# A change to a kernel

A Trainium2 kernel in raw Bass for eight cores. Each change is traced through the code before it is run; then its result is given, and at the end why.

## The inputs

From the reference program:

~~~python
kernel_name = 'mk_seq_preln_d2_jaxref_r8_fe4e90'
~~~

The reference program's inputs, by name, type and shape, before any split over the cores:

~~~text
L0_attn_hidden_states: float32 [4, 512, 256]
L0_attn_Wq: float32 [256, 2048]
L0_attn_Wk: float32 [256, 2048]
L0_attn_Wv: float32 [256, 2048]
L0_attn_conv_q: float32 [2048, 4]
L0_attn_conv_k: float32 [2048, 4]
L0_attn_conv_v: float32 [2048, 4]
L0_attn_Wf1: float32 [256, 128]
L0_attn_Wf2: float32 [128, 128]
L0_attn_Wb: float32 [256, 16]
L0_attn_A_log: float32 [16]
L0_attn_dt_bias: float32 [128]
L0_attn_Wg: float32 [256, 2048]
L0_attn_bg: float32 [2048]
L0_attn_norm_w: float32 [128]
L0_attn_Wo: float32 [2048, 256]
L0_ffn_router_w: float32 [256, 8]
L0_ffn_gate_w: float32 [8, 256, 256]
L0_ffn_up_w: float32 [8, 256, 256]
L0_ffn_down_w: float32 [8, 256, 256]
L0_ffn_shared_gate_w: float32 [256, 256]
L0_ffn_shared_up_w: float32 [256, 256]
L0_ffn_shared_down_w: float32 [256, 256]
L1_attn_Wq: float32 [256, 256]
L1_attn_bq: float32 [256]
L1_attn_Wk: float32 [256, 256]
L1_attn_bk: float32 [256]
L1_attn_Wv: float32 [256, 256]
L1_attn_bv: float32 [256]
L1_attn_Wo: float32 [256, 256]
L1_attn_bo: float32 [256]
L1_attn_slopes: float32 [16]
L1_ffn_positions: int32 [2, 128]
L1_ffn_ln1_w: float32 [256]
L1_ffn_ln2_w: float32 [256]
L1_ffn_q_w: float32 [3072, 256]
L1_ffn_kv_w: float32 [4160, 256]
L1_ffn_o_w: float32 [256, 2048]
L1_ffn_gate_w: float32 [16, 256]
L1_ffn_w1: float32 [16, 352, 256]
L1_ffn_w2: float32 [16, 256, 176]
L1_ffn_sh_gu_w: float32 [704, 256]
L1_ffn_sh_down_w: float32 [256, 352]
~~~

## The kernel

This version passes the check below. Parts that the changes do not touch are left out, as marked.

~~~python
from contextlib import ExitStack
import numpy as np
from concourse import mybir
P = 128
F32 = mybir.dt.float32
BF16 = mybir.dt.bfloat16
I32 = mybir.dt.int32
ALU = mybir.AluOpType
ACT = mybir.ActivationFunctionType
AX_X = mybir.AxisListType.X
B, T, D = 4, 512, 256
CORES = 8
PAIR = CORES // B
TPB = T // P
KC = D // P
# ... lines 16 to 18 left out
H = 16
BANK = 512
DH = 128
NG = 8
TAPS = 4
LEVELS = 7
HALF = P // 2
SMALL = 5
NEAR = 1 << SMALL
NEARS = P // NEAR
SLOTS = 4
GROUPS = H // SLOTS
CELLS = SLOTS * TPB
WIDE = SLOTS * T
# ... lines 33 to 35 left out
SLOT = 32
# ... lines 37 to 40 left out
    def sb(name, shape, dt=F32):
        return ctx.enter_context(nc.sbuf_tensor(name, shape, dt))
    def ps(name, shape):
        return ctx.enter_context(nc.psum_tensor(name, shape, F32))
    def sem(name):
        return ctx.enter_context(nc.semaphore(name))
# ... lines 47 to 51 left out
        sb, ps, sem = pools(nc, ctx)
# ... lines 53 to 64 left out
def norm_block(nc, tag, X, XT, ident, eps, rms_weight=None, kept=None, rows_out=None, rms_eps=None,
               prefetch=None):
# ... lines 67 to 69 left out
        sb, ps, sem = pools(nc, ctx)
# ... lines 71 to 74 left out
        scale = sb(tag + "scale", [P, tiles])
# ... lines 76 to 82 left out
        bank = [ps(f"{tag}bank{t}", [P, KC, P]) for t in range(tiles)]
# ... lines 84 to 90 left out
        w_loaded = sem(tag + "w_loaded")
# ... lines 92 to 172 left out
        sb, ps, sem = pools(nc, ctx)
# ... lines 174 to 191 left out
        sb, ps, sem = pools(nc, ctx)
        self.W = sb("W", [P, 4, KC, SLOTS * DH])
# ... lines 194 to 197 left out
        self.near_eye = sb("near_eye", [P, NEAR])
        self.const_loaded = sem("const_loaded")
        self.w_loaded = sem("a_w_loaded")
# ... lines 201 to 222 left out
        self.tiles, self.written = tiles, written
        self.place = {x: n for n, (x, _) in enumerate(order)}
        self.taken = [t for _, t in order]
    def tile(self, x):
        return self.tiles[self.place[x] % len(self.tiles)]
    def free(self, x):
        n = self.place[x] - len(self.tiles)
        return self.taken[n] if n >= 0 else (self.written, 0)
    def full(self, x):
        return self.written, self.place[x] + 1
def delta_block(nc, X, XT, beta, ident, decay_dram, w, dw, gw):
    PRE = 3 * SLOTS
    NL = LEVELS + 2
    LOWER, UPPER = slice(0, HALF), slice(HALF, P)
    EIGHT = CELLS // 2
    with ExitStack() as ctx:
        sb, ps, sem = pools(nc, ctx)
        W, cw, nw, bg = gw.W, gw.cw, gw.nw, gw.bg
        mask, near_eye = gw.mask, gw.near_eye
        wo = sb("wo", [P, SLOTS, D])
        vkq = [sb(nm, [P, WIDE]) for nm in ("VT", "KT", "QT")]
        VT, KT, QT = vkq
        gate = sb("gate", [P, CELLS, DH])
        bv = sb("bv", [P, CELLS, DH])
# ... lines 247 to 256 stand in the diff
        BY = sb("BY", [P, CELLS, HALF])
        Tm = sb("Tm", [P, CELLS, HALF])
        R = sb("R", [P, CELLS, P])
        Aqk = sb("Aqk", [P, CELLS, P])
        S = [sb(f"S{j}", [P, SLOTS, DH]) for j in range(2)]
# ... lines 262 to 271 left out
        brk = sb("brk", [P, CELLS])
        cc = sb("cc", [P, CELLS])
# ... lines 274 to 283 left out
        bankY = ps("bankY", [P, BANK])
        bankD = ps("bankD", [P, BANK])
        bankT = ps("bankT", [P, BANK])
        bankZ = ps("bankZ", [P, BANK])
        P_written, Q_written, Y_written = sem("P_written"), sem("Q_written"), sem("Y_written")
        D_written, T_written, Z_written = sem("D_written"), sem("T_written"), sem("Z_written")
        const_loaded, w_loaded, g_loaded = gw.const_loaded, gw.w_loaded, gw.g_loaded
# ... lines 291 to 303 left out
        const_set, zero_set = sem("const_set"), sem("zero_set")
# ... lines 305 to 310 left out
        squared = sem("squared")
# ... lines 312 to 322 stand in the diff
        ysq_ready = sem("ysq_ready")
# ... lines 324 to 354 left out
            return order + [out(GROUPS - 1, TPB - 2), out(GROUPS - 1, TPB - 1)]
# ... lines 356 to 372 stand in the diff
        def d_units():
# ... lines 374 to 380 stand in the diff
        def t_units():
# ... lines 382 to 388 stand in the diff
            return order
        def z_units():
# ... lines 391 to 393 left out
            for g in range(GROUPS):
# ... lines 395 to 400 stand in the diff
        QU = Units(bankQ, Q_written, q_units())
        YU = Units([bankY], Y_written, y_units())
        DU = Units([bankD], D_written, d_units())
        TU = Units([bankT], T_written, t_units())
        ZU = Units([bankZ], Z_written, z_units())
# ... lines 406 to 412 left out
        def upper(ap, s):
            return ap.rearrange("p i (n two s) -> p i n two s", two=2, s=s)[:, :, :, 1, :]
        def lower(ap, s):
            return ap.rearrange("p i (n two s) -> p i n two s", two=2, s=s)[:, :, :, 0, :]
        def flat(ap):
            return ap.rearrange("p a b -> p (a b)")
        def near(j):
            return slice(NEAR * j, NEAR * (j + 1))
        def cells(bank, n):
            return bank.rearrange("p (i n) -> p i n", n=n)
# ... lines 423 to 426 left out
        def groups(body):
            for grp in range(GROUPS):
# ... lines 429 to 434 stand in the diff
            return 16 * SLOTS * (len(range(k % 2, NL, 2)) * grp + k // 2 + 1)
        @block.sync
        def _(sp):
# ... lines 438 to 440 left out
            sp.wait_ge(lev_ready, LEVELS + 1)
            sp.dma_start(decay_dram[LEVELS], pref).then_inc(lev_stored, 16)
# ... lines 443 to 474 left out
        def _(pool):
# ... lines 476 to 485 left out
            for k in range(LEVELS):
# ... lines 487 to 494 left out
                then(nc.gpsimd.tensor_tensor(sv[:, :, 0, :], sv[:, :, 0, :],
                                             pv[:, :, 1, s - 1:s].broadcast_to([P, nb, s]), ALU.mult))
# ... lines 497 to 519 stand in the diff
                then(nc.gpsimd.tensor_scalar(ss[:, v], sq[:, v], 1e-6, None, ALU.add))
                then(nc.gpsimd.tensor_tensor(rr[:, v], ss[:, v], mhalf[:, :], ALU.pow))
                if which == 0:
                    bt = flat(beta[:, SLOTS * grp:SLOTS * (grp + 1), :])
                    if grp == 0:
                        pool.wait_ge(d_act, 5)
                    then(nc.gpsimd.tensor_tensor(brk[:, :], rr[:, v], bt, ALU.mult))
                    nc.gpsimd.tensor_tensor(cc[:, :], brk[:, :], rr[:, v], ALU.mult).then_inc(norm_ready, 1)
                else:
                    then(nc.gpsimd.tensor_scalar(rq[:, :], rr[:, v], float(DH) ** -0.5, None, ALU.mult))
                    then(nc.gpsimd.tensor_scalar(rq2[:, :], rq[:, :], 1.0 / DH, None, ALU.mult))
                    nc.gpsimd.tensor_tensor(rq2[:, :], rq2[:, :], rq[:, :], ALU.mult).then_inc(norm_ready, 1)
            def scale_y(c, grp):
# ... lines 533 to 538 left out
                nc.gpsimd.tensor_tensor(y1[c % 2][:, :, :], y1[c % 2][:, :, :],
                                        yscale[:, c, :].unsqueeze(2).broadcast_to([P, SLOTS, DH]),
                                        ALU.mult).then_inc(y_scaled, 1)
# ... lines 542 to 552 stand in the diff
                for k in (*range(4, LEVELS), LEVELS + 1, LEVELS):
                    scale(k, grp)
                pool.wait_ge(norm_ready, 2 * (grp + 1))
# ... lines 556 to 562 left out
        def _(act):
            act.wait_ge(const_loaded, 16 * gw.CONSTS)
            def tap(n, g):
                k, b = divmod(n, SLOTS)
                x = ("proj", g, n)
                act.wait_ge(*PU.full(x))
                nc.scalar.activation(vkq[k][:, b * T:(b + 1) * T], PU.tile(x)[:, :], ACT.Copy,
                                     scale=cw[:, k, SLOTS * g + b, TAPS - 1:TAPS]).then_inc(tap_done, 1)
            def silu(n, g):
                k, b = divmod(n, SLOTS)
                act.wait_ge(conv_step, (TAPS - 1) * (PRE * g + n + 1))
                v = vkq[k][:, b * T:(b + 1) * T]
                nc.scalar.activation(v, v, ACT.Silu).then_inc(silu_done, 1)
# ... lines 576 to 600 left out
            def take_y(grp, c):
# ... lines 602 to 605 left out
                nc.scalar.activation(flat(yT[c % 2][:, :, :]), bankZ[:, :], ACT.Copy,
                                     scale=nw[:, 0:1]).then_inc(yT_ready, 1)
            def body(grp, more):
                def squares(m):
                    units = norm_units(m)
                    x = ("norm", grp, m)
                    act.wait_ge(*units.full(x))
# ... lines 613 to 616 left out
                def silu_gates(b):
# ... lines 618 to 623 stand in the diff
                    i = slice(EIGHT * h, EIGHT * (h + 1))
                    bank = QU.tile(x)[:, :].rearrange("p (i w n) -> p w i n", i=EIGHT, w=2)
# ... lines 626 to 629 left out
                def take_far(b):
# ... lines 631 to 633 left out
                    bank = QU.tile(x)[LOWER, :].rearrange("p (i w n) -> p w i n", i=TPB, w=2)
                    nc.scalar.activation(BY[LOWER, i, :], bank[:, 0], ACT.Copy)
                    nc.scalar.activation(Aqk[LOWER, i, UPPER], bank[:, 1], ACT.Copy).then_inc(far_pairs_ready, 1)
# ... lines 637 to 639 left out
                for m in range(2 * SLOTS):
                    squares(m)
                    if grp and m == 0:
# ... lines 643 to 669 stand in the diff
                act.wait_ge(*TU.full(("join", grp)))
                for j in (0, 2):
                    last = nc.scalar.activation(R[near(j), :, near(j + 1)], cells(bankT[near(j), :], NEAR), ACT.Copy,
                                                scale=-1.0)
# ... lines 674 to 717 left out
        @block.tensor
# ... lines 719 to 731 stand in the diff
                for b in range(SLOTS):
                    last = nc.tensor.transpose(bankZ[:, b * P:(b + 1) * P], y1[c % 2][:, b, :], ident[:, :])
                last.then_inc(Z_written, 1)
            def y_out(grp, c):
                x = ("out", grp, c)
                pe.wait_ge(yT_ready, TPB * grp + c + 1)
                pe.wait_ge(*PU.free(x))
# ... lines 739 to 756 left out
            pe.wait_ge(zero_set, 4)
# ... lines 758 to 770 stand in the diff
                    x = ("norm", grp, m)
                    pe.wait_ge(silu_done, PRE * grp + SLOTS * (1 + which) + b + 1)
                    pe.wait_ge(*units.free(x))
                    for i in range(4):
                        t = 4 * b + i
                        last = nc.tensor.transpose(units.tile(x)[:, i * P:(i + 1) * P],
                                                   (KT, QT)[which][:, t * P:(t + 1) * P], ident[:, :])
                    last.then_inc(units.written, 1)
                def turn_values(b):
                    x = ("vt", grp, b)
                    pe.wait_ge(*PU.free(x))
                    for i in range(4):
                        t = 4 * b + i
                        last = nc.tensor.transpose(PU.tile(x)[:, i * P:(i + 1) * P], VT[:, t * P:(t + 1) * P],
                                                   ident[:, :])
                    last.then_inc(P_written, 1)
                def tokens(t, j):
                    return slice(t * P + NEAR * j, t * P + NEAR * (j + 1))
                def diagonal():
                    x = ("diag", grp)
                    pe.wait_ge(silu_done, PRE * (grp + 1))
                    pe.wait_ge(*QU.free(x))
                    for t in range(CELLS):
                        for j in range(NEARS):
# ... lines 795 to 813 stand in the diff
                    pe.wait_ge(q_scaled, LEVELS * grp + SMALL + 1)
                    pe.wait_ge(*QU.free(x))
                    for i in range(EIGHT):
                        t = EIGHT * h + i
                        for rows_ in (LOWER, UPPER):
                            of = t * P + rows_.start
                            out = QU.tile(x)[rows_, i * HALF:(i + 1) * HALF]
                            last = mm(out.rearrange("p (w n) -> p w n", w=2), KQ[SMALL % 2][:, 0, of:of + HALF],
                                      KQ[SMALL % 2][:, :, of + NEAR:of + HALF])
                    last.then_inc(Q_written, 1)
                def far_pairs(b):
                    x = ("far", grp, b)
                    pe.wait_ge(scaled, NL * grp + LEVELS)
                    pe.wait_ge(q_scaled, LEVELS * (grp + 1))
                    pe.wait_ge(*QU.free(x))
                    for i in range(TPB):
                        of = (TPB * b + i) * P
                        out = QU.tile(x)[LOWER, i * P:(i + 1) * P]
# ... lines 832 to 875 stand in the diff
                    last.then_inc(D_written, 1)
                    pe.wait_ge(*TU.free(("join", grp)))
# ... lines 878 to 881 left out
                    last.then_inc(T_written, 1)
                def far_a(h):
                    pe.wait_ge(far_pairs_ready, SLOTS * grp + 2 * (h + 1))
                    pe.wait_ge(tm_spread, grp + 1)
                    pe.wait_ge(tm_joined, grp + 1)
                    pe.wait_ge(*YU.free(("far", grp, h)))
                    for i in range(EIGHT):
                        t = EIGHT * h + i
                        last = mm(bankY[UPPER, i * HALF:(i + 1) * HALF], BY[LOWER, t, :], Tm[LOWER, t, :])
# ... lines 891 to 897 stand in the diff
                        t = EIGHT * h + i
                        last = mm(bankT[LOWER, i * HALF:(i + 1) * HALF], BY[UPPER, t, :], R[UPPER, t, UPPER])
                    last.then_inc(T_written, 1)
                def turn_keys(b):
                    x = ("kt", grp, b)
                    pe.wait_ge(scaled, NL * grp + LEVELS + 1)
                    pe.wait_ge(*PU.free(x))
# ... lines 905 to 908 left out
                    last.then_inc(P_written, 1)
# ... lines 910 to 949 stand in the diff
                join_b()
# ... lines 951 to 1015 left out
            y_out(GROUPS - 1, TPB - 1)
# ... lines 1017 to 1024 stand in the diff
            dve.wait_ge(const_loaded, 16 * gw.CONSTS)
# ... lines 1026 to 1071 left out
            def body(grp, more):
                dve.wait_ge(g_loaded, 32 * (grp + 1))
                def add_gates(b):
                    units = gate_units(b)
                    x = ("gate", grp, b)
                    dve.wait_ge(*units.full(x))
                    nc.vector.tensor_tensor(chunk_of(gate[:, :, :], b), cells(units.tile(x)[:, :], DH),
                                            cells(bg[:, :], DH), ALU.add).then_inc(gate_added, 1)
                def scale_q(k):
                    dve.wait_ge(dec_loaded[k % 2], loads_of(grp, k))
# ... lines 1082 to 1129 stand in the diff
                add_gates(0)
                if grp:
                    scale_q(0)
                add_gates(1)
# ... lines 1134 to 1167 stand in the diff
                    nc.vector.tensor_tensor(BY[UPPER, i, :], cells(bankY[UPPER, :], HALF),
                                            cc[UPPER, i].unsqueeze(2).broadcast_to([HALF, EIGHT, HALF]),
                                            ALU.mult).then_inc(far_y_ready, 1)
                dve.wait_ge(gate_done, TPB * (grp + 1))
                dve.wait_ge(scaled, NL * (grp + 1))
# ... lines 1173 to 1220 left out
        sb, ps, sem = pools(nc, ctx)
# ... lines 1222 to 1300 left out
        sb, ps, sem = pools(nc, ctx)
        self.gate_up, self.down = gate_up, down
        self.experts, self.width = gate_up.shape[0], gate_up.shape[2]
# ... lines 1304 to 1316 left out
def experts_block(nc, tag, X, XT, shared, router, ew, ident, kept=None, rows=None, prefetch=None, store=None):
# ... lines 1318 to 1327 left out
        sb, ps, sem = pools(nc, ctx)
# ... lines 1329 to 1338 left out
            scale, shift = (sb(tag + x, [P, tiles]) for x in ("scale", "shift"))
# ... lines 1340 to 1493 left out
        sb, ps, sem = pools(nc, ctx)
# ... lines 1495 to 1498 left out
        self.bv, self.bo = (sb("c_b" + x, [P, D]) for x in "vo")
# ... lines 1500 to 1525 left out
    R = 6
# ... lines 1527 to 1537 left out
        sb, ps, sem = pools(nc, ctx)
# ... lines 1539 to 1550 left out
        oraw, wide = whole[0:2], whole[2]
# ... lines 1552 to 1807 left out
        sb, ps, sem = pools(nc, ctx)
        self.w, self.consts = w, consts
        self.W = [sb(f"l_W{j}", [P, 3, KC, SLOTS * NOPE]) for j in range(self.BUFFERS)]
# ... lines 1811 to 1814 left out
        self.w_loaded = [sem(f"l_w_loaded{j}") for j in range(self.BUFFERS)]
# ... lines 1816 to 1818 left out
        for k, (nm, first) in enumerate((("q_wT", 0), ("kv_wT", 0), ("kv_wT", H * NOPE))):
# ... lines 1820 to 1830 left out
        for grp in range(1, self.BUFFERS):
# ... lines 1832 to 1850 left out
        sb, ps, sem = pools(nc, ctx)
        W, wo, pick, mask = lw.W, lw.wo, lw.pick, lw.mask
        mask_loaded, pick_loaded, w_loaded, wo_loaded = lw.mask_loaded, lw.pick_loaded, lw.w_loaded, lw.wo_loaded
# ... lines 1854 to 1895 left out
            def project(x):
                kind, i = x
                bank = use(x)
                grp, a = divmod(i, TPB if kind == "v" else SLOTS)
                if a == 0:
                    pe.wait_ge(w_loaded[grp % WB], 48 * (grp // WB + 1))
                m = W[grp % WB]
                for c in range(KC):
                    flags = {"start": c == 0, "stop": c == KC - 1}
                    if kind == "q":
                        last = nc.tensor.matmul(bank[:, 0:QW], m[:, 0, c, a * NOPE:(a + 1) * NOPE],
                                                XT_own[:, c, :], **flags)
                    elif kind == "k":
                        last = nc.tensor.matmul(bank[:, :], m[:, 1, c, a * NOPE:(a + 1) * NOPE],
                                                XT[:, c, :], **flags)
                    else:
                        last = nc.tensor.matmul(bank[:, :], XT[:, c, a * P:(a + 1) * P], m[:, 2, c, :], **flags)
                last.then_inc(p_written, 1)
# ... lines 1914 to 2065 left out
def network(nc, w, consts, decay_dram, qk_dram, out):
    with ExitStack() as ctx:
        sb, ps, sem = pools(nc, ctx)
        X = sb("X", [P, TPB, D])
        XT = sb("XT", [P, KC, T])
# ... lines 2071 to 2084 left out
        with ExitStack() as part:
            ew = ExpertWeights(nc, part, "e0_", w["L0_ffn_gate_up"], w["L0_ffn_down"])
            kept = [part.enter_context(nc.sbuf_tensor("kept_" + x, [P, TPB], F32)) for x in ("scale", "shift")]
# ... lines 2088 to 2120 left out
    near_eye = (p[:, None] % NEAR == np.arange(NEAR)[None, :]).astype(np.float32)
# ... lines 2122 to 2159 left out
    wide = np.zeros((H, SLOT, D), x["L1_attn_Wo"].dtype)
# ... lines 2161 to 2180 left out
    for core in range(CORES):
# ... lines 2182 to 2196 left out
    for core in range(CORES):
# ... lines 2198 to 2201 left out
~~~

## The check

Each version is built for the chip and then run in the instruction-level simulator with its race detector on. The run must end, and the outputs must be finite and agree with the reference within bounds. A version can fail by a data race, a semaphore race, a deadlock, NaN or inf, wrong values, a read of memory that it has not written, or a refusal by the build. The simulator fills memory that was never written with NaN and refuses most reads of bytes that still belong to an earlier tile. The race detector takes semaphore waits and drains, with what follows from them, as order. Queue order serves between TensorE's matmuls and transposes, except in the row-tile case below; on another engine it does not order a compute instruction's write after an earlier compute instruction's read, whatever the distance. It also counts as data races, when nothing orders them, two engines on one PSUM bank and 32-partition quadrant, reads included; two matmuls from different row tiles of one tiling mode into one bank and quadrant; and two Pool instructions in which different Q7 cores both read or both write the same 16 partitions, the cores being counted from each operand's start partition. A wait on an engine's compute instruction covers its earlier compute instructions. Most reads of SBUF or PSUM bytes last written under another tensor's name are refused, padding included.

## Change 1, to the kernel above

~~~diff
--- before.py
+++ after.py
@@ -247,10 +247,12 @@
         ktm = sb("ktm", [P, CELLS, DH])
         dec = sb("dec", [P, 2, WIDE])
         KQ = [sb(f"KQ{j}", [P, 2, WIDE]) for j in range(2)]
-        KQP = sb("KQP", [P, 2, WIDE])
+        KQP = KQ[1]
         Bc = [sb(f"Bc{l}", [P, CELLS, NEAR]) for l in range(SMALL)]
+        Qd = sb("Qd", [P, CELLS, P])
+        LL = sb("LL", [P, SMALL, CELLS, NEAR])
         Aqc = sb("Aqc", [P, CELLS, NEAR])
-        Tc = sb("Tc", [P, CELLS, NEAR])
+        Tc = LL[:, SMALL - 1, :, :]
         Rc = sb("Rc", [P, CELLS, NEAR])
         Ysb = sb("Ysb", [P, CELLS, NEAR])
         B5 = sb("B5", [P, CELLS, NEAR])
@@ -312,11 +314,14 @@
         scaled, q_scaled, q_last = sem("scaled"), sem("q_scaled"), sem("q_last")
         norm_ready = sem("norm_ready")
         bv_ready, ktm_ready = sem("bv_ready"), sem("ktm_ready")
-        diag_ready, pairs_ready = sem("diag_ready"), sem("pairs_ready")
+        diag_ready, pairs_ready, b_ready = sem("diag_ready"), sem("pairs_ready"), sem("b_ready")
+        b_turned, b_scaled, pairs_taken = sem("b_turned"), sem("b_scaled"), sem("pairs_taken")
+        L_taken, p_taken = sem("L_taken"), sem("p_taken")
         near_pairs_ready, far_pairs_ready = sem("near_pairs_ready"), sem("far_pairs_ready")
-        y_ready, far_y_ready = sem("y_ready"), sem("far_y_ready")
-        T_ready, R_ready = sem("T_ready"), sem("R_ready")
-        aqk_spread, tm_spread, r_spread = sem("aqk_spread"), sem("tm_spread"), sem("r_spread")
+        join_y_ready, far_y_ready = sem("join_y_ready"), sem("far_y_ready")
+        Q_turned, R_ready = sem("Q_turned"), sem("R_ready")
+        aqk_spread, tm_spread, R_spread = sem("aqk_spread"), sem("tm_spread"), sem("R_spread")
+        Q_spread, R_cleared = sem("Q_spread"), sem("R_cleared")
         tm_joined, r_joined, r_whole = sem("tm_joined"), sem("r_joined"), sem("r_whole")
         R1_ready, U_ready, S_ready = sem("R1_ready"), sem("U_ready"), sem("S_ready")
         y_gated = sem("y_gated")
@@ -356,17 +361,20 @@
         def q_units():
             order = []
             for g in range(GROUPS):
+                order += [(("pairs", g, l), (pairs_taken, SMALL * g + l + 1)) for l in range(SMALL)]
                 order += [(("diag", g), (diag_ready, g + 1))]
-                order += [(("pairs", g, l), (pairs_ready, SMALL * g + l + 1)) for l in range(SMALL)]
                 order += [(("near", g, h), (near_pairs_ready, 2 * g + h + 1)) for h in range(2)]
                 order += [(("far", g, b), (far_pairs_ready, SLOTS * g + b + 1)) for b in range(SLOTS)]
                 order += [(("s", g, c), (S_ready, (TPB - 1) * g + c + 1)) for c in range(TPB - 1)]
             return order
+        def product(g, l, h, q):
+            return ("p", g, l, h, q), (p_taken, 4 * (SMALL * g + l) + 2 * h + q + 1)
         def y_units():
             order = []
             for g in range(GROUPS):
                 order += [(("gate", g, b), (gate_added, TPB * g + b + 1)) for b in range(1, TPB, 2)]
-                order += [(("a", g, l), (y_ready, (SMALL + 1) * g + l + 1)) for l in range(SMALL + 1)]
+                order += [product(g, l, 0, 0) for l in range(SMALL)]
+                order += [(("join", g), (join_y_ready, g + 1))]
                 order += [(("far", g, h), (far_y_ready, 2 * g + h + 1)) for h in range(2)]
                 order += [(("y", g, c), (R1_ready, (TPB - 1) * g + c)) for c in range(1, TPB)]
             return order
@@ -374,7 +382,7 @@
             order = []
             for g in range(GROUPS):
                 order += [(("gate", g, b), (gate_added, TPB * g + b + 1)) for b in range(0, TPB, 2)]
-                order += [(("t", g, l), (T_ready, SMALL * g + l + 1)) for l in range(SMALL)]
+                order += [product(g, l, 0, 1) for l in range(SMALL)]
                 order += [(("join", g), (tm_joined, g + 1))]
                 order += [(("o", g, c), (y_gated, TPB * g + c + 1)) for c in range(TPB)]
             return order
@@ -382,7 +390,7 @@
             order = []
             for g in range(GROUPS):
                 order += [(("norm", g, m), (squared, 2 * SLOTS * g + m + 1)) for m in range(0, 2 * SLOTS, 2)]
-                order += [(("r", g, l), (R_ready, SMALL * g + l + 1)) for l in range(SMALL)]
+                order += [product(g, l, 1, 0) for l in range(SMALL)]
                 order += [(("join", g), (r_joined, g + 1))]
                 order += [(("far", g, h), (r_whole, 2 * g + h + 1)) for h in range(2)]
                 order += [(("u", g, c), (U_ready, TPB * g + c + 1)) for c in range(TPB)]
@@ -395,6 +403,7 @@
                 if g:
                     order += [turn(g - 1, TPB - 1)]
                 order += [(("norm", g, m), (squared, 2 * SLOTS * g + m + 1)) for m in range(1, 2 * SLOTS, 2)]
+                order += [product(g, l, 1, 1) for l in range(SMALL)]
                 order += [turn(g, c) for c in range(TPB - 1)]
             return order + [turn(GROUPS - 1, TPB - 1)]
         PU = Units(bankP, P_written, p_units())
@@ -429,6 +438,10 @@
                 body(grp, grp < GROUPS - 1)
         def gate_units(b):
             return DU if b % 2 == 0 else YU
+        def product_units(h):
+            return (YU, DU) if h == 0 else (TU, ZU)
+        def eight(h):
+            return slice(EIGHT * h, EIGHT * (h + 1))
         def norm_units(m):
             return TU if m % 2 == 0 else ZU
         def loads_of(grp, k):
@@ -497,23 +510,29 @@
                 then(nc.gpsimd.tensor_tensor(pv[:, :, 1, :], pv[:, :, 1, :],
                                              pv[:, :, 0, s - 1:s].broadcast_to([P, nb, s]), ALU.mult))
             nc.gpsimd.sem_inc(lev_ready, 1)
+            def by_head(out, a, b):
+                for h in range(SLOTS):
+                    v = slice(h * T, (h + 1) * T)
+                    last = nc.gpsimd.tensor_tensor(out[:, v], a[:, v], b[:, v], ALU.mult)
+                return last
             def scale(k, grp):
                 d = dec[:, k % 2, :]
                 pool.wait_ge(dec_loaded[k % 2], loads_of(grp, k))
                 if k < LEVELS:
                     if k >= 2:
                         pool.wait_ge(*QU.full(("pairs", grp, k - 2)))
+                    elif grp and k:
+                        pool.wait_ge(*DU.full(("o", grp - 1, TPB - 1)))
                     elif grp:
-                        pool.wait_ge(*QU.full(("near", grp - 1, 1) if k else ("far", grp - 1, SLOTS - 1)))
-                    nc.gpsimd.tensor_tensor(KQ[k % 2][:, 0, :], KT[:, :], d, ALU.mult).then_inc(scaled, 1)
+                        pool.wait_ge(*QU.full(("far", grp - 1, SLOTS - 1)))
+                    by_head(KQ[k % 2][:, 0, :], KT[:, :], d).then_inc(scaled, 1)
                 elif k == LEVELS:
-                    if grp:
-                        pool.wait_ge(*DU.full(("o", grp - 1, TPB - 1)))
+                    pool.wait_ge(*QU.full(("near", grp, 1)))
                     nc.gpsimd.tensor_copy(pend[:, :], d.rearrange("p (t n) -> p t n", n=P)[:, :, P - 1])
-                    nc.gpsimd.tensor_tensor(KQP[:, 0, :], KT[:, :], d, ALU.mult).then_inc(scaled, 1)
-                    nc.gpsimd.tensor_tensor(KQP[:, 1, :], QT[:, :], d, ALU.mult).then_inc(q_last, 1)
+                    by_head(KQP[:, 0, :], KT[:, :], d).then_inc(scaled, 1)
+                    by_head(KQP[:, 1, :], QT[:, :], d).then_inc(q_last, 1)
                 else:
-                    nc.gpsimd.tensor_tensor(d, KT[:, :], d, ALU.mult).then_inc(scaled, 1)
+                    by_head(d, KT[:, :], d).then_inc(scaled, 1)
             def norms(which, grp):
                 pool.wait_ge(squared, 2 * SLOTS * grp + SLOTS * (which + 1))
                 v = slice(which * CELLS, (which + 1) * CELLS)
@@ -542,11 +561,12 @@
             pool.wait_ge(silu_done, 2 * SLOTS)
             scale(0, 0)
             def body(grp, more):
+                norms(0, grp)
                 if grp == 0:
-                    norms(0, grp)
                     scale(1, grp)
                 else:
-                    norms(0, grp)
+                    pool.wait_ge(*TU.full(("u", grp - 1, TPB - 1)))
+                    nc.gpsimd.memset(R[:, :, :], 0.0).then_inc(R_cleared, 1)
                 scale(2, grp)
                 scale(3, grp)
                 norms(1, grp)
@@ -618,6 +638,18 @@
                     act.wait_ge(gate_added, TPB * grp + b + 1)
                     v = chunk_of(gate[:, :, :], b)
                     nc.scalar.activation(v, v, ACT.Silu).then_inc(gate_done, 1)
+                def spread_q(l, h):
+                    act.wait_ge(Q_turned, 2 * (SMALL * grp + l) + h + 1)
+                    for j in range(NEARS):
+                        last = nc.scalar.activation(Qd[near(j), eight(h), near(j)], Rc[near(j), eight(h), :], ACT.Copy)
+                    last.then_inc(Q_spread, 1)
+                def spread_r():
+                    act.wait_ge(R_ready, grp + 1)
+                    if grp:
+                        act.wait_ge(R_cleared, grp)
+                    for j in range(NEARS):
+                        last = nc.scalar.activation(R[near(j), :, near(j)], Rc[near(j), :, :], ACT.Copy)
+                    last.then_inc(R_spread, 1)
                 def take_near(h):
                     x = ("near", grp, h)
                     act.wait_ge(*QU.full(x))
@@ -643,27 +675,31 @@
                         take_y(grp - 1, TPB - 1)
                 for b in range(TPB):
                     silu_gates(b)
-                if more:
-                    act.wait_ge(w_loaded, 48 * (grp + 2))
-                    for n in range(SLOTS):
-                        tap(n, grp + 1)
-                        if n:
-                            silu(n - 1, grp + 1)
+                for h in range(2):
+                    spread_q(0, h)
                 take_near(0)
                 take_near(1)
+                for l in range(1, SMALL):
+                    spread_q(l, 0)
+                    if more:
+                        if l == 1:
+                            act.wait_ge(w_loaded, 48 * (grp + 2))
+                        tap(l - 1, grp + 1)
+                    spread_q(l, 1)
+                    if more and l > 1:
+                        silu(l - 2, grp + 1)
                 act.wait_ge(pairs_ready, SMALL * (grp + 1))
                 for j in range(NEARS):
                     last = nc.scalar.activation(Aqk[near(j), :, near(j)], Aqc[near(j), :, :], ACT.Copy)
                 last.then_inc(aqk_spread, 1)
                 take_far(0)
-                act.wait_ge(T_ready, SMALL * (grp + 1))
+                act.wait_ge(p_taken, 4 * SMALL * (grp + 1))
                 nc.scalar.activation(Tm[near(0), :, near(0)], Tc[near(0), :, :], ACT.Copy)
                 nc.scalar.activation(Tm[near(1), :, near(1)], Tc[near(1), :, :], ACT.Copy).then_inc(tm_spread, 1)
                 take_far(1)
-                act.wait_ge(R_ready, SMALL * (grp + 1))
-                for j in range(NEARS):
-                    last = nc.scalar.activation(R[near(j), :, near(j)], Rc[near(j), :, :], ACT.Copy)
-                last.then_inc(r_spread, 1)
+                spread_r()
+                if more:
+                    silu(SLOTS - 2, grp + 1)
                 act.wait_ge(*DU.full(("join", grp)))
                 nc.scalar.activation(Tm[near(1), :, near(0)], cells(bankD[near(1), :], NEAR), ACT.Copy,
                                      scale=-1.0).then_inc(tm_joined, 1)
@@ -719,13 +755,17 @@
         def _(pe):
             def mm(out, lhsT, rhs, first=True, last=True):
                 return nc.tensor.matmul(out, lhsT, rhs, start=first, stop=last)
-            def project(n, g):
+            def project_part(n, g, c):
                 k, b = divmod(n, SLOTS)
                 x = ("proj", g, n)
-                pe.wait_ge(*PU.free(x))
+                if c == 0:
+                    pe.wait_ge(*PU.free(x))
+                last = mm(PU.tile(x)[:, :], W[:, k, c, b * DH:(b + 1) * DH], XT[:, c, :], c == 0, c == KC - 1)
+                if c == KC - 1:
+                    last.then_inc(P_written, 1)
+            def project(n, g):
                 for c in range(KC):
-                    last = mm(PU.tile(x)[:, :], W[:, k, c, b * DH:(b + 1) * DH], XT[:, c, :], c == 0, c == KC - 1)
-                last.then_inc(P_written, 1)
+                    project_part(n, g, c)
             def y_turn(grp, c):
                 pe.wait_ge(*ZU.free(("turn", grp, c)))
                 pe.wait_ge(y_scaled, TPB * grp + c + 1)
@@ -758,13 +798,14 @@
             pe.wait_ge(const_loaded, 16 * gw.CONSTS)
             pe.wait_ge(d_act, 5)
             def body(grp, more):
-                def gates(b):
+                def gates(b, c):
                     units = gate_units(b)
                     x = ("gate", grp, b)
-                    pe.wait_ge(*units.free(x))
-                    for c in range(KC):
-                        last = mm(units.tile(x)[:, :], XT[:, c, b * P:(b + 1) * P], W[:, 3, c, :], c == 0, c == KC - 1)
-                    last.then_inc(units.written, 1)
+                    if c == 0:
+                        pe.wait_ge(*units.free(x))
+                    last = mm(units.tile(x)[:, :], XT[:, c, b * P:(b + 1) * P], W[:, 3, c, :], c == 0, c == KC - 1)
+                    if c == KC - 1:
+                        last.then_inc(units.written, 1)
                 def norm(m):
                     which, b = divmod(m, SLOTS)
                     units = norm_units(m)
@@ -795,19 +836,21 @@
                             last = mm(QU.tile(x)[near(j), t * NEAR:(t + 1) * NEAR], KT[:, tokens(t, j)],
                                       QT[:, tokens(t, j)])
                     last.then_inc(Q_written, 1)
-                def pairs(l):
+                def pairs(l, b):
                     x = ("pairs", grp, l)
                     s = 1 << l
-                    pe.wait_ge(scaled, NL * grp + l + 1)
-                    pe.wait_ge(q_scaled, LEVELS * grp + l + 1)
-                    pe.wait_ge(*QU.free(x))
-                    for t in range(CELLS):
+                    if b == 0:
+                        pe.wait_ge(scaled, NL * grp + l + 1)
+                        pe.wait_ge(q_scaled, LEVELS * grp + l + 1)
+                        pe.wait_ge(*QU.free(x))
+                    for t in range(TPB * b, TPB * (b + 1)):
                         for j in range(NEARS):
                             out = QU.tile(x)[near(j), t * NEAR:(t + 1) * NEAR]
                             kq = KQ[l % 2][:, :, tokens(t, j)]
                             last = mm(out.rearrange("p (w n s) -> p w n s", w=2, s=s), kq[:, 0, :],
                                       kq.rearrange("p w (n two s) -> p w n two s", two=2, s=s)[:, :, :, 1, :])
-                    last.then_inc(Q_written, 1)
+                    if b == SLOTS - 1:
+                        last.then_inc(Q_written, 1)
                 def near_pairs(h):
                     x = ("near", grp, h)
                     pe.wait_ge(scaled, NL * grp + SMALL + 1)
@@ -832,44 +875,35 @@
                         last = mm(out.rearrange("p (w n) -> p w n", w=2), KQ[0][:, 0, of:of + HALF],
                                   KQ[0][:, :, of + HALF:of + P])
                     last.then_inc(Q_written, 1)
-                def merge_a(l):
-                    x = ("a", grp, l)
-                    pe.wait_ge(pairs_ready, SMALL * grp + l + 1)
+                def eliminate(l, h):
+                    pe.wait_ge(Q_spread, 2 * (SMALL * grp + l) + h + 1)
                     if l:
-                        pe.wait_ge(T_ready, SMALL * grp + l)
-                    pe.wait_ge(*YU.free(x))
-                    for t in range(CELLS):
-                        for j in range(NEARS):
-                            last = mm(bankY[near(j), t * NEAR:(t + 1) * NEAR], Bc[l][near(j), t, :],
-                                      Tc[near(j), t, :] if l else near_eye[near(j), :])
-                    last.then_inc(Y_written, 1)
-                def merge_b(l):
-                    pe.wait_ge(y_ready, (SMALL + 1) * grp + l + 1)
-                    if l:
-                        pe.wait_ge(R_ready, SMALL * grp + l)
-                    pe.wait_ge(*DU.free(("t", grp, l)))
-                    for t in range(CELLS):
-                        for j in range(NEARS):
-                            last = mm(bankD[near(j), t * NEAR:(t + 1) * NEAR],
-                                      Rc[near(j), t, :] if l else near_eye[near(j), :], Ysb[near(j), t, :])
-                    last.then_inc(D_written, 1)
-                    pe.wait_ge(*TU.free(("r", grp, l)))
-                    for t in range(CELLS):
-                        for j in range(NEARS):
-                            last = mm(bankT[near(j), t * NEAR:(t + 1) * NEAR], Ysb[near(j), t, :],
-                                      Rc[near(j), t, :] if l else near_eye[near(j), :])
-                    last.then_inc(T_written, 1)
+                        pe.wait_ge(p_taken, 4 * (SMALL * grp + l - 1) + 2 * (h + 1))
+                    else:
+                        pe.wait_ge(pairs_taken, SMALL * (grp + 1))
+                    levels = slice(l, SMALL) if l else slice(0, SMALL - 1)
+                    wide = NEAR * (levels.stop - levels.start)
+                    for q in range(2):
+                        x, units = ("p", grp, l, h, q), product_units(h)[q]
+                        pe.wait_ge(*units.free(x))
+                        for i in range(TPB):
+                            t = EIGHT * h + TPB * q + i
+                            for j in range(NEARS):
+                                out = units.tile(x)[near(j), i * wide:(i + 1) * wide]
+                                last = mm(out.rearrange("p (w n) -> p w n", n=NEAR), Qd[:, t, near(j)],
+                                          LL[:, levels, t, :])
+                        last.then_inc(units.written, 1)
                 def join_a():
                     pe.wait_ge(near_pairs_ready, 2 * (grp + 1))
-                    pe.wait_ge(T_ready, SMALL * (grp + 1))
-                    pe.wait_ge(*YU.free(("a", grp, SMALL)))
+                    pe.wait_ge(p_taken, 4 * SMALL * (grp + 1))
+                    pe.wait_ge(*YU.free(("join", grp)))
                     for t in range(CELLS):
                         for j in (0, 2):
                             last = mm(bankY[near(j + 1), t * NEAR:(t + 1) * NEAR], B5[near(j), t, :], Tc[near(j), t, :])
                     last.then_inc(Y_written, 1)
                 def join_b():
-                    pe.wait_ge(y_ready, (SMALL + 1) * (grp + 1))
-                    pe.wait_ge(R_ready, SMALL * (grp + 1))
+                    pe.wait_ge(join_y_ready, grp + 1)
+                    pe.wait_ge(R_ready, grp + 1)
                     pe.wait_ge(*DU.free(("join", grp)))
                     for t in range(CELLS):
                         last = mm(bankD[near(1), t * NEAR:(t + 1) * NEAR], Rc[near(1), t, :], Ysb[near(1), t, :])
@@ -891,7 +925,7 @@
                     last.then_inc(Y_written, 1)
                 def far_b(h):
                     pe.wait_ge(far_y_ready, 2 * grp + h + 1)
-                    pe.wait_ge(r_spread, grp + 1)
+                    pe.wait_ge(R_spread, grp + 1)
                     pe.wait_ge(r_joined, grp + 1)
                     pe.wait_ge(*TU.free(("far", grp, h)))
                     for i in range(EIGHT):
@@ -910,40 +944,46 @@
                 if grp:
                     project(PRE - 1, grp)
                 pe.wait_ge(g_loaded, 32 * (grp + 1))
-                gates(0)
+                gates(0, 0)
+                gates(0, 1)
                 norm(0)
-                gates(1)
+                gates(1, 0)
+                gates(1, 1)
                 if grp:
                     y_out(grp - 1, TPB - 2)
                     y_turn(grp - 1, TPB - 1)
                 norm(1)
-                gates(2)
                 norm(2)
                 if grp:
                     y_out(grp - 1, TPB - 1)
                 norm(3)
-                gates(3)
-                norm(4)
-                norm(5)
+                for l in range(SMALL):
+                    pairs(l, 0)
+                    if l < SLOTS:
+                        norm(SLOTS + l)
+                    pairs(l, 1)
+                    if l < 2:
+                        gates(2 + l, 0)
+                    elif l < SLOTS:
+                        turn_values(2 * (l - 2))
+                    pairs(l, 2)
+                    if l < 2:
+                        gates(2 + l, 1)
+                    elif l < SLOTS:
+                        turn_values(2 * (l - 2) + 1)
+                    pairs(l, 3)
                 diagonal()
-                pairs(0)
-                norm(6)
-                norm(7)
-                for b in range(SLOTS):
-                    turn_values(b)
-                pairs(1)
+                near_pairs(0)
+                near_pairs(1)
+                if more:
+                    pe.wait_ge(w_loaded, 48 * (grp + 2))
                 for l in range(SMALL):
-                    merge_a(l)
+                    eliminate(l, 0)
                     if more and l < SLOTS:
-                        if l == 0:
-                            pe.wait_ge(w_loaded, 48 * (grp + 2))
-                        project(l, grp + 1)
-                    merge_b(l)
-                    if l + 2 < SMALL:
-                        pairs(l + 2)
-                    elif l + 2 == SMALL:
-                        near_pairs(0)
-                        near_pairs(1)
+                        project_part(l, grp + 1, 0)
+                    eliminate(l, 1)
+                    if more and l < SLOTS:
+                        project_part(l, grp + 1, 1)
                 far_pairs(0)
                 far_pairs(1)
                 join_a()
@@ -1017,8 +1057,9 @@
         @block.vector
         def _(dve):
             for l in range(SMALL):
-                last = nc.vector.memset(Bc[l][:, :, :], 0.0)
-            last.then_inc(zero_set, 1)
+                nc.vector.memset(Bc[l][:, :, :], 0.0)
+            nc.vector.memset(Aqc[:, :, :], 0.0).then_inc(diag_ready, 1)
+            nc.vector.memset(Qd[:, :, :], 0.0).then_inc(zero_set, 1)
             nc.vector.memset(R[:, :, :], 0.0).then_inc(zero_set, 1)
             nc.vector.memset(Aqk[:, :, :], 0.0).then_inc(zero_set, 1)
             nc.vector.memset(Tm[:, :, :], 0.0).then_inc(zero_set, 1)
@@ -1082,48 +1123,86 @@
                     dve.wait_ge(silu_done, PRE * (grp + 1))
                     if k >= 2:
                         dve.wait_ge(*QU.full(("pairs", grp, k - 2)))
+                    elif grp and k:
+                        dve.wait_ge(*DU.full(("o", grp - 1, TPB - 1)))
                     elif grp:
-                        dve.wait_ge(*QU.full(("near", grp - 1, 1) if k else ("far", grp - 1, SLOTS - 1)))
+                        dve.wait_ge(*QU.full(("far", grp - 1, SLOTS - 1)))
                     s = 1 << k
                     nc.vector.tensor_tensor(up(KQ[k % 2][:, 1, :], s), up(QT[:, :], s), up(dec[:, k % 2, :], s),
                                             ALU.mult).then_inc(q_scaled, 1)
+                def take_values(b):
+                    x = ("vt", grp, b)
+                    dve.wait_ge(*PU.full(x))
+                    nc.vector.tensor_tensor(bv[:, 4 * b:4 * b + 4, :], cells(PU.tile(x)[:, :], DH),
+                                            brk[:, 4 * b:4 * b + 4].unsqueeze(2).broadcast_to([P, 4, DH]),
+                                            ALU.mult).then_inc(bv_ready, 1)
                 def take_diagonal():
-                    x = ("diag", grp)
-                    dve.wait_ge(*QU.full(x))
-                    nc.vector.tensor_tensor(Aqc[:, :, :], cells(QU.tile(x)[:, :], NEAR),
-                                            near_eye[:, :].unsqueeze(1).broadcast_to([P, CELLS, NEAR]),
-                                            ALU.mult).then_inc(diag_ready, 1)
+                    dve.wait_ge(*QU.full(("diag", grp)))
+                    dve.wait_ge(pairs_ready, SMALL * (grp + 1))
+                    eye = near_eye[:, :].unsqueeze(1).broadcast_to([P, CELLS, NEAR])
+                    nc.vector.copy_predicated(Aqc[:, :, :], eye.bitcast(I32),
+                                              cells(QU.tile(("diag", grp))[:, :], NEAR)).then_inc(diag_ready, 1)
                 def take_pairs(l):
                     x = ("pairs", grp, l)
-                    s = 1 << l
+                    s, k = 1 << l, SMALL * grp + l
                     own = mask[:, l, :].unsqueeze(1).broadcast_to([P, CELLS, NEAR // 2])
                     own = own.rearrange("p i (n s) -> p i n s", s=s)
                     dve.wait_ge(*QU.full(x))
+                    dve.wait_ge(pairs_taken, k)
                     dve.wait_ge(diag_ready, grp + 1)
-                    bank = QU.tile(x)[:, :].rearrange("p (i w n s) -> p w i n s", i=CELLS, w=2, s=s)
-                    nc.vector.tensor_tensor(upper(Bc[l][:, :, :], s), bank[:, 0], own, ALU.mult)
-                    nc.vector.copy_predicated(upper(Aqc[:, :, :], s), own.bitcast(I32), bank[:, 1]
+                    bank = QU.tile(x)
+                    sides = bank[:, :].rearrange("p (i w n s) -> p w i n s", i=CELLS, w=2, s=s)
+                    nc.vector.tensor_tensor(upper(Bc[l][:, :, :], s), sides[:, 0], own, ALU.mult).then_inc(b_ready, 1)
+                    nc.vector.copy_predicated(upper(Aqc[:, :, :], s), own.bitcast(I32), sides[:, 1]
                                               ).then_inc(pairs_ready, 1)
-                def take_a(l):
-                    dve.wait_ge(*YU.full(("a", grp, l)))
+                    dve.wait_ge(b_ready, k + 1)
+                    dve.wait_ge(pairs_ready, k + 1)
+                    nc.vector.transpose(bank[:, :], flat(Bc[l][:, :, :])).then_inc(b_turned, 1)
+                    dve.wait_ge(b_turned, k + 1)
+                    if l == 0:
+                        dve.wait_ge(norm_ready, 2 * grp + 1)
+                    scale = cc[:, :].unsqueeze(2).broadcast_to([P, CELLS, NEAR])
+                    if l:
+                        nc.vector.tensor_tensor(LL[:, l - 1, :, :], cells(bank[:, :], NEAR), scale, ALU.mult
+                                                ).then_inc(pairs_taken, 1)
+                        return
+                    nc.vector.tensor_tensor(cells(bank[:, :], NEAR), cells(bank[:, :], NEAR), scale, ALU.mult
+                                            ).then_inc(b_scaled, 1)
+                    dve.wait_ge(b_scaled, grp + 1)
+                    nc.vector.transpose(flat(Rc[:, :, :]), bank[:, :]).then_inc(Q_turned, 2)
+                    nc.vector.tensor_tensor(Tc, near_eye[:, :].unsqueeze(1).broadcast_to([P, CELLS, NEAR]),
+                                            cells(bank[:, :], NEAR), ALU.subtract).then_inc(pairs_taken, 1)
+                def subtract(l, h, q, levels, width):
+                    units = product_units(h)[q]
+                    first = l if l else 0
+                    t = slice(EIGHT * h + TPB * q, EIGHT * h + TPB * (q + 1))
+                    bank = units.tile(("p", grp, l, h, q))[:, 0:TPB * width]
+                    bank = bank.rearrange("p (i w n) -> p w i n", i=TPB, n=NEAR)
+                    v = LL[:, levels, t, :]
+                    return nc.vector.tensor_tensor(v, v, bank[:, levels.start - first:levels.stop - first], ALU.subtract)
+                def take_products(l, h):
+                    last = SMALL if l else SMALL - 1
+                    width = NEAR * (last - l)
+                    k = 2 * (SMALL * grp + l) + h
+                    for q in range(2):
+                        dve.wait_ge(*product_units(h)[q].full(("p", grp, l, h, q)))
+                        if l == SMALL - 1:
+                            subtract(l, h, q, slice(l, SMALL), width).then_inc(p_taken, 1)
+                        else:
+                            subtract(l, h, q, slice(l, l + 1), width).then_inc(L_taken, 1)
+                    if l < SMALL - 1:
+                        dve.wait_ge(L_taken, 4 * ((SMALL - 1) * grp + l) + 2 * (h + 1))
+                        nc.vector.transpose(flat(Rc[:, eight(h), :]), flat(LL[:, l, eight(h), :])).then_inc(Q_turned, 1)
+                        for q in range(2):
+                            subtract(l, h, q, slice(l + 1, last), width).then_inc(p_taken, 1)
+                def turn_inverse():
+                    dve.wait_ge(p_taken, 4 * SMALL * (grp + 1))
+                    nc.vector.transpose(flat(Rc[:, :, :]), flat(Tc)).then_inc(R_ready, 1)
+                def take_join():
+                    dve.wait_ge(*YU.full(("join", grp)))
                     nc.vector.tensor_tensor(Ysb[:, :, :], cells(bankY[:, :], NEAR),
                                             cc[:, :].unsqueeze(2).broadcast_to([P, CELLS, NEAR]),
-                                            ALU.mult).then_inc(y_ready, 1)
-                def take_b(l):
-                    s = 1 << l
-                    eye = near_eye[:, :].unsqueeze(1).broadcast_to([P, CELLS, NEAR])
-                    dve.wait_ge(*DU.full(("t", grp, l)))
-                    t, d = Tc[:, :, :], cells(bankD[:, :], NEAR)
-                    if l:
-                        nc.vector.tensor_tensor(lower(t, s), lower(t, s), lower(d, s), ALU.subtract).then_inc(T_ready, 1)
-                    else:
-                        nc.vector.tensor_tensor(t, eye, d, ALU.subtract).then_inc(T_ready, 1)
-                    dve.wait_ge(*TU.full(("r", grp, l)))
-                    r, d = Rc[:, :, :], cells(bankT[:, :], NEAR)
-                    if l:
-                        nc.vector.tensor_tensor(upper(r, s), upper(r, s), upper(d, s), ALU.subtract).then_inc(R_ready, 1)
-                    else:
-                        nc.vector.tensor_tensor(r, eye, d, ALU.subtract).then_inc(R_ready, 1)
+                                            ALU.mult).then_inc(join_y_ready, 1)
                 if grp:
                     mean_squares(grp - 1, TPB - 1)
                     conv(PRE - 1, grp)
@@ -1134,34 +1213,35 @@
                 if grp:
                     add_out(grp - 1, TPB - 2)
                     scale_q(1)
-                add_gates(2)
                 if grp:
                     add_out(grp - 1, TPB - 1)
-                add_gates(3)
                 if not grp:
                     scale_q(0)
                     scale_q(1)
-                take_diagonal()
                 take_pairs(0)
-                dve.wait_ge(norm_ready, 2 * grp + 1)
-                for b in range(SLOTS):
-                    x = ("vt", grp, b)
-                    dve.wait_ge(*PU.full(x))
-                    nc.vector.tensor_tensor(bv[:, 4 * b:4 * b + 4, :], cells(PU.tile(x)[:, :], DH),
-                                            brk[:, 4 * b:4 * b + 4].unsqueeze(2).broadcast_to([P, 4, DH]),
-                                            ALU.mult).then_inc(bv_ready, 1)
+                add_gates(2)
                 scale_q(2)
                 take_pairs(1)
+                add_gates(3)
+                scale_q(3)
+                take_pairs(2)
+                take_values(0)
+                take_values(1)
+                scale_q(4)
+                take_pairs(3)
+                take_values(2)
+                take_values(3)
+                scale_q(5)
+                take_pairs(4)
+                scale_q(6)
+                take_diagonal()
                 for l in range(SMALL):
-                    take_a(l)
+                    for h in range(2):
+                        take_products(l, h)
                     if more and l:
                         conv(l - 1, grp + 1)
-                    take_b(l)
-                    if l + 3 < LEVELS:
-                        scale_q(l + 3)
-                    if l + 2 < SMALL:
-                        take_pairs(l + 2)
-                take_a(SMALL)
+                turn_inverse()
+                take_join()
                 for h in range(2):
                     dve.wait_ge(*YU.full(("far", grp, h)))
                     i = slice(EIGHT * h, EIGHT * (h + 1))
~~~

### Trace

1. Hunks in order.
- Buffers: KQP becomes KQ[1]; Qd and LL are new; Tc becomes LL level 4.
- Semaphores: b_ready, b_turned, b_scaled, pairs_taken, L_taken, p_taken, join_y_ready, Q_turned, Q_spread, R_cleared and R_spread replace y_ready, T_ready and r_spread. R_ready counts once a group.
- Unit lists: Q has the five pairs first, then diag, near, far, s. Y, D, T and Z get "p" products.
- Pool: by_head, new waits in `scale`, an R memset.
- ACT: spread_q, spread_r, a new order.
- PE: split project, gates and pairs; eliminate replaces merge_a and merge_b; diagonal moves behind the pairs.
- DVE: memsets, of which Aqc's increments diag_ready; take_pairs with transposes, take_products, turn_inverse, take_join; a new order.

2. Space. Qd is 16·128·4 = 8192 bytes and LL is 5·16·32·4 = 10240. KQP gives back 2·2048·4 = 16384 and Tc 2048. The net is 0, so the allocation does not grow.

3. Startup counts. `pe.wait_ge(zero_set, 4)` meets Qd, R, Aqk and Tm: four increments. Bc and Aqc are cleared by DVE before that, and `nc.vector.memset(Aqc[:, :, :], 0.0).then_inc(diag_ready, 1)` leaves diag_ready at 1. take_pairs waits `diag_ready, grp + 1`: 1 in group 0 (the memset), 2 in group 1 (take_diagonal(0)). That use agrees with an offset of one: take_diagonal(g) brings the count to g + 2.

4. Does every other reader of diag_ready allow for the offset? The Q list still says `order += [(("diag", g), (diag_ready, g + 1))]`. `free(x)` returns the taken pair of the unit that last held the bank. For g = 0 that is diag_ready ≥ 1, which the startup memset meets. For g = 1 it is 2, which take_diagonal(0) meets. The release therefore never depends on the read it should cover.

5. Who reuses the diag bank? In group 0 the places are pairs 0–4, diag 5, near0 6, near1 7, far0 8. The declaration of bankQ is left out. PSUM has eight banks, per the Trainium skill's PSUM page; Y, D, T and Z take four, so P and Q share four, two each being the natural split. With two, near1 (7) gets the diag bank and waits `self.taken[5]`, diag_ready ≥ 1. With one, near0 would wait the same. With three, far0 would, and it stands behind eliminate.

6. Does another wait of near_pairs(1) cover take_diagonal? Its waits:
- `scaled` ≥ 6, from Pool's scale(5).
- `q_scaled` ≥ 6, from DVE's scale_q(5). DVE runs `scale_q(5)`, `take_pairs(4)`, `scale_q(6)`, `take_diagonal()`, so this covers nothing behind scale_q(5).
- QU.free, diag_ready ≥ 1, already met.

near_pairs(0), in front on PE, waits place 4's release, pairs_taken ≥ 5, the end of take_pairs(4). That also precedes take_diagonal. The PE order is `diagonal()`, `near_pairs(0)`, `near_pairs(1)`; the next PE wait on later DVE work is eliminate's, behind both.

On the other side, take_diagonal waits QU.full(diag), Q_written ≥ 6, and pairs_ready ≥ 5, then reads that bank through `copy_predicated`. Q_written reaches 8 only when near1 ends, and nothing makes near1 wait for the read. A TensorE write and a VectorE read thus meet on one bank and the same quadrants, unordered; near1 also overwrites bytes that DVE may still need.

7. Does Pool or ACT supply the missing edge? scale(5) precedes near1 and waits only `QU.full(("pairs", grp, 3))`. take_near reads near1 after the write. Neither waits on take_diagonal. The finding stands for two banks, in every group.

8. Remaining places: eliminate. At l = 0 the levels are 0..3, wide is 128, and four cells fill 512 columns. At l = 1 the levels are 1..4, again 128; at l = 4 wide is 32. K is 128 and each output is one 32-partition column tile, so one row position serves. Qd is zero off its diagonal blocks from the memset behind zero_set.

9. Product counts. p_taken gains four per level in the order (h, q), and `product` gives 4·(5g+l)+2h+q+1, so YU at l = 1 waits 1, the first increment. L_taken is read only at 4·(4g+l)+2(h+1), with four levels per group: l = 3, h = 1 in group 0 gives 16, the last increment. Q_turned gains 2 from take_pairs(0) and 1 per half for l = 0..3, ten in all; spread_q(1,0) waits 3, take_products(0,0)'s increment. These agree.

10. Rc rewrite. take_products(0,0) overwrites Rc[eight(0)], which ACT's spread_q(0,0) reads. The product it waits for comes from eliminate, which waits `Q_spread` ≥ 1, so the read is done.

11. Aqc to Aqk. ACT waits only pairs_ready ≥ 5, which precedes take_diagonal, but spread_q(4,1) ran before it on Q_turned = 10, incremented by DVE behind take_diagonal. A wait on an engine's compute instruction covers its earlier compute instructions, so the diagonal is present.

12. KQP on KQ[1]. scale(LEVELS) waits `QU.full(("near", grp, 1))`, the last read of KQ[1] as level 5; scale and scale_q at k = 1 wait for the last "o" product of the group before. These hold on the printed lines.

13. Operands. VectorE transposes work on 32×32 blocks of fp32, and each instruction has one tensor input from PSUM at most; writes to PSUM are four bytes wide. Nothing printed looks refusable, and no cycle of waits shows: squares(7) needs only norm(7), inside pairs(3), while DVE's take_pairs needs no ACT spread.

14. Weighing. The first and only fault found is the diag release that is one short after the Aqc memset began counting on diag_ready. It lets near_pairs(1) write the bank while take_diagonal may read it, from group 0 on, whatever the timing. The bank count is the one unseen line. The forecast is a data race on a PSUM bank.

Verdict before the run: it fails with a data race (chance of passing: 5 in 100).

### Result

The version failed with a data race.

~~~text
PsumBankConflict: PSUM bank conflict (core 0): PE WRITE(bankQ1) and the earlier DVE READ(bankQ1) both use PSUM bank 3, partitions 0-31, and nothing orders them: the earlier instruction is DVE instruction #109 and engine PE is only synchronized with DVE instructions through #107.
Prior Instruction I-7167 : DVE CopyPredicated wait:S[pairs_ready]>=5 out=[dt.float32@Aqc_set:[[512, 128], [1, 512]]] in=[dt.int32@near_eye_set:[[32, 128], [0, 16], [1, 32]], dt.float32@bankQ1_set:[[512, 128], [1, 512]]]  update:S[diag_ready]++1
Current Instruction I-2494 :  PE Matmult wait:S[diag_ready]>=1 out=[dt.float32@bankQ1_set:[[512, 64], [1, 64]]] in=[dt.float32@KQ1_set+1056:[[4096, 128], [2048, 2], [1, 32]], dt.float32@KQ1_set+1024:[[4096, 128], [1, 64]]] start_tensor_calc=True stop_tensor_calc=True tile_size=(128, 64) tile_position=(0, 0) 
~~~

## Trying a fix

Steps 4 to 6 found it. The PE Matmult with wait `diag_ready`>=1 is near_pairs(1) on bankQ1. The DVE CopyPredicated, #109, is take_diagonal's read, whose own increment brings diag_ready to 2. The repair must release the diag unit at g + 2, counting the Aqc memset.

~~~diff
--- before.py
+++ after.py
@@ -363,5 +363,5 @@
             for g in range(GROUPS):
                 order += [(("pairs", g, l), (pairs_taken, SMALL * g + l + 1)) for l in range(SMALL)]
-                order += [(("diag", g), (diag_ready, g + 1))]
+                order += [(("diag", g), (diag_ready, g + 2))]
                 order += [(("near", g, h), (near_pairs_ready, 2 * g + h + 1)) for h in range(2)]
                 order += [(("far", g, b), (far_pairs_ready, SLOTS * g + b + 1)) for b in range(SLOTS)]
~~~

The next user of the diag bank now waits for diag_ready 2 in group 0 and 3 in group 1, each added by take_diagonal. That read needs take_pairs(4), scale_q(6) and the diagonal matmuls, none of which waits for near1, so no cycle appears. take_pairs keeps g + 1, which is right for its memset. No space changes. The remaining risk is a second fault in the new product or R ordering, partly behind left-out lines. Chance of passing: 83 in 100.

The patched version failed with a data race.

~~~text
RaceCondition: Single-core race (core 0)
READ(VT) without proper synchronization with prior op WRITE(VT) which is Activation instruction #126, but this READ is only synchronized with Activation instructions through #125.
Prior Instruction I-1085 : ACT Activation wait:S[conv_step]>=45 out=[dt.float32@VT_set+1024:[[2048, 128], [1, 512]]] in=[dt.float32@VT_set+1024:[[2048, 128], [1, 512]], 0, 1, 0] func=ActivationFunctionType.Silu  update:S[silu_done]++1
Current Instruction I-1106 : ACT Activation wait:S[conv_step]>=45 out=[dt.float32@VT_set+1024:[[2048, 128], [1, 512]]] in=[dt.float32@VT_set+1024:[[2048, 128], [1, 512]], 0, 1, 0] func=ActivationFunctionType.Silu  update:S[silu_done]++1
~~~

### A second try, on top of the first

The bank conflict is gone, so the first cause held; a fault it hid now shows. Both the prior write and the current read are ACT Silu instructions on VT at offset 1024, head 2, with conv_step>=45. That is 3 * (12 + 2 + 1): silu(2, 1), issued twice. The change's loop runs `silu(l - 2, grp + 1)` for l = 2, 3, 4, so for n = 0, 1, 2; then `silu(SLOTS - 2, grp + 1)` behind spread_r repeats n = 2. The second call applies Silu to its own result, with no wait for #126, and counts silu_done once too often. The repair must issue each n once, as before the change. Dropping the later call keeps the loop's even lag: conv(2) stands at DVE's l = 3, before the loop's silu(2) at l = 4. The printed taps, convs and project parts run n = 0 to 3 once each.

~~~diff
--- before.py
+++ after.py
@@ -699,6 +699,4 @@
                 take_far(1)
                 spread_r()
-                if more:
-                    silu(SLOTS - 2, grp + 1)
                 act.wait_ge(*DU.full(("join", grp)))
                 nc.scalar.activation(Tm[near(1), :, near(0)], cells(bankD[near(1), :], NEAR), ACT.Copy,
~~~

Silu for n = 0, 1, 2 now runs once each, as in the kernel before the change, so silu_done is no longer one ahead; the left-out part likely still issues n = 3 onward. The remaining silu(2) waits for conv(2), which DVE runs directly behind take_products(3, 1), the source of spread_q(4, 1), so no cycle appears. Group 1's later work has not yet been seen by the detector, and a third fault there, in R or KQ[1], is the main risk. Chance of passing: 77 in 100.

The patched version passed the check.

The pass confirms that with `(diag_ready, g + 2)` and one silu(2) the check finds no further fault; the patched version was not run on a chip. The first edit removed the bank conflict by itself, and the second removed the race that then showed. Both cure. What is given up is the unsafe overlap of near_pairs(1) with take_diagonal's read. That silu(3) stands in left-out lines was a guess, marked likely.

## Why change 1 failed

Two engines may not use one PSUM bank and quadrant unordered, by the check and the Trainium skill's PSUM page. Before the change the printed increment of `diag_ready` was take_diagonal's own, so `g + 1` released the bank only after the read.

The second fault falls under another part of the check: queue order serves only between TensorE instructions, so an ACT read of what an earlier ACT instruction wrote needs a wait or an explicit drain. Before the change the printed calls issued silu for n = 0, 1 and 2 of the next group once each, and each waited for its own conv steps; the call for n = 3 is not printed. The repeated call waited for a count already met, and a wait would not have made it right: Silu applied twice gives other values, and the extra `silu_done` can meet a later wait early.

A chip can be harmed: the page reports a bank collision, with wrong data for the reader, and the write may replace scores not yet read. Not run on a chip.

The trace in hindsight. The forecast was right. Step 4 decided it, with steps 5 and 6 tracing the bank's reuse.

Step 7 is false where scale(5) "waits only" on pairs 3: `scale` also waits `dec_loaded[k % 2]`. The SP lines behind that are left out; the first message settles that they give no edge. So step 14's "one unseen line" is also wrong.

Step 5 guessed two Q banks; the bank's name and unit 7's wait fit that.

Step 14's "first and only fault found" left one out. Neither the trace nor the first try noticed that Change 1 issues silu(2) of the next group twice; the first try's forecast looked for a second fault in the product or R ordering instead. The patched version passed once the repeated call was gone. Comparing the calls before and after the change, n by n, would have shown it.

To carry over. When a change adds an increment to an existing semaphore, recheck every threshold on it, including those stored in bank-release lists, and ask whether the new increment alone can meet a wait meant for a later read. When it moves calls into another loop, list the arguments that each place issues and check that each occurs once.
